# A change to a kernel

A Trainium2 kernel in raw Bass for eight cores. Each change is traced through the code before it is run; then its result is given, and at the end why.

## The inputs

From the reference program:

~~~python
kernel_name = 'mk_prb_d1_jaxref_4096_d99dc6'
def setup_inputs(seed: int = 0):
    np.random.seed(seed)
    _w = jnp.asarray
    def _L0_attn_setup():
        import jax, jax.numpy as jnp
        import numpy as np
        import math
        NUM_HEADS = 32
        HEAD_DIM = 128
        HIDDEN = NUM_HEADS * HEAD_DIM
        BATCH = 2
        SEQ = 2048
        def _alibi_slopes(n_heads):
            closest_pow2 = 2 ** math.floor(math.log2(n_heads))
            base = 2.0 ** (-2.0 ** (-(math.log2(closest_pow2) - 3)))
            slopes = [base ** i for i in range(1, closest_pow2 + 1)]
            if closest_pow2 != n_heads:
                extra_base = 2.0 ** (-2.0 ** (-(math.log2(2 * closest_pow2) - 3)))
                n_extra = min(closest_pow2, n_heads - closest_pow2)
                slopes += [extra_base ** i for i in range(1, 2 * n_extra + 1, 2)]
            return jnp.asarray(slopes, dtype=jnp.float32)
        key = jax.random.key(seed)
        k1, k2, k3, k4 = jax.random.split(key, 4)
        hidden_states = jax.random.normal(k1, (BATCH, SEQ, HIDDEN), dtype=jnp.float32)
        Wq = jax.random.normal(k2, (HIDDEN, HIDDEN), dtype=jnp.float32) * 0.02
        Wkv = jax.random.normal(k3, (HIDDEN, 2 * HEAD_DIM), dtype=jnp.float32) * 0.02
        Wo = jax.random.normal(k4, (HIDDEN, HIDDEN), dtype=jnp.float32) * 0.02
        return {'hidden_states': hidden_states, 'Wq': Wq, 'Wkv': Wkv, 'Wo': Wo}
    _L0_attn_in = _L0_attn_setup()
    def _L0_ffn_setup():
        import jax, jax.numpy as jnp
        import numpy as np
        BLOCK = 32
        key = jax.random.key(seed)
        k1, k2, k3 = jax.random.split(key, 3)
        B, S, I, O = (2, 2048, 4096, 4096)
        A = jax.random.normal(k1, (B, S, I), dtype=jnp.float32)
        w_q = jax.random.randint(k2, (O, I), 0, 255, dtype=jnp.int32)
        scales = jax.random.uniform(k3, (O, I // BLOCK), dtype=jnp.float32) * 0.05
        return {'A': A, 'w_q': w_q, 'scales': scales}
    _L0_ffn_in = _L0_ffn_setup()
    _d = {
        "L0_attn_hidden_states": _L0_attn_in["hidden_states"],
        "L0_attn_Wq": _L0_attn_in["Wq"],
        "L0_attn_Wkv": _L0_attn_in["Wkv"],
        "L0_attn_Wo": _L0_attn_in["Wo"],
        "L0_ffn_w_q": _L0_ffn_in["w_q"],
        "L0_ffn_scales": _L0_ffn_in["scales"],
    }
    _x0 = _d["L0_attn_hidden_states"]
    _d["L0_attn_hidden_states"] = jax.random.normal(jax.random.fold_in(jax.random.key(seed), 1), (4, 2048, 4096), dtype=_x0.dtype)
    del _x0
    return _d
~~~

## The kernel

This version passes the check below.

~~~python
import math
from contextlib import ExitStack
import numpy as np
import ml_dtypes
import concourse.bass as bass
import concourse.mybir as mybir
from concourse.bass_utils import run_bass_kernel_spmd
F32 = mybir.dt.float32
BF16 = mybir.dt.bfloat16
I32 = mybir.dt.int32
AF = mybir.ActivationFunctionType
ALU = mybir.AluOpType
B, S, D = 4, 2048, 4096
NH, HD = 32, 128
NT = 16
NOB = D // 128
ATT_SCALE = 1.0 / math.sqrt(HD)
BIG = 3.0e38
def _alibi_slopes(n_heads):
    cp2 = 2 ** math.floor(math.log2(n_heads))
    base = 2.0 ** (-2.0 ** (-(math.log2(cp2) - 3)))
    slopes = [base ** i for i in range(1, cp2 + 1)]
    if cp2 != n_heads:
        eb = 2.0 ** (-2.0 ** (-(math.log2(2 * cp2) - 3)))
        ne = min(cp2, n_heads - cp2)
        slopes += [eb ** i for i in range(1, 2 * ne + 1, 2)]
    return slopes
SLOPES = [float(s) for s in _alibi_slopes(NH)]
def pos_of(j):
    return 3 - j if j < 4 else j
def j_at(p):
    return 3 - p if p < 4 else p
def key_slot(t):
    return 2 * j_at(t) if t < 8 else 2 * (t - 8) + 1
def load_blocks(half):
    return [2 * j_at(p) + half for p in range(8)] + [2 * i + 1 - half for i in range(8)]
ORDER = [7, 0, 6, 1, 5, 2, 4, 3]
ITEMS = [(h, j) for h in range(NH) for j in ORDER]
NI = len(ITEMS)
LAG = 5
NORM = 2
def chunks_of(j):
    n = 256 * (j + 1)
    return [(0, n)] if n <= 1024 else [(0, 1024), (1024, n)]
def on_pe(j):
    return j == 7
CH0 = [0]
for _h, _j in ITEMS:
    CH0.append(CH0[-1] + len(chunks_of(_j)))
NCH = CH0[NI]
P_OFF = [256 * sum(_j + 1 for _j in ORDER[:_i]) for _i in range(8)]
NGR = 2 * NH
def group_count(g):
    return 2 * (g // 8 + (1 if g % 8 > ORDER.index(7) else 0))
Q_FILL = {4: [(0, 0)], 6: [(1, 0)], 8: [(0, 1)], 9: [(1, 1)], 10: [(2, 0)], 11: [(2, 1)],
          12: [(3, 0)], 13: [(3, 1)], 15: [(4, 0)], 16: [(4, 1)]}
NH1 = 5
QG = []
for _t in range(NT + 1):
    QG += Q_FILL.get(_t, [])
NQ1 = len(QG)
QG += [(h, qc) for h in range(NH1, NH) for qc in range(2)]
QIDX = {g: i for i, g in enumerate(QG)}
PAIR = 9
QSTEPS = (len(QG) - NQ1) // 2 * PAIR
def q_done(h):
    return max(QIDX[(h, 0)], QIDX[(h, 1)]) + 1
def q_upto(g):
    if g < 0:
        return 0
    p, r = g // PAIR, g % PAIR + 1
    return min((len(QG) - NQ1) * 32, 64 * p + (r * 8 if r <= 4 else 32 + (r - 4) * 32 // 5))
FF0 = QSTEPS + 4
NSTEP = NI + LAG + 1
def f_upto(g):
    if g < NI:
        return max(0, (g + 1 - FF0) * 32 // (NI - FF0))
    return 32 + (g + 1 - NI) * 32 // (NSTEP - NI)
def build_rel(half):
    out = np.zeros((128, 2048), dtype=np.float64)
    qi = np.arange(128)[:, None]
    for s in range(16):
        off = (s // 2 * 2 + half if s % 2 == 0 else s // 2 * 2 + 1 - half) * 128
        k = off + np.arange(128)[None, :] - (14 + half) * 128 - qi
        out[:, s * 128:(s + 1) * 128] = np.where(k <= 0, k, -1e30)
    return out.astype(np.float32)
SCRATCH = 8192
BASE = SCRATCH + 128
O_XNT = BASE
O_QAT = O_XNT + 65536
O_KT = O_QAT + 65536
O_VT = O_KT + 4096
O_WQ = O_VT + 4096
O_R = O_WQ + 16384
O_SB = O_R + 8192
O_PB = O_SB + 12288
O_PT = O_PB + 18432
O_SM = O_PT + 18432
def build_nc():
    nc = bass.Bass("TRN2", target_bir_lowering=False, dynamic_dma_scratch_size=SCRATCH)
    x_d = nc.dram_tensor("x", [S, D], F32, kind="ExternalInput").ap()
    xT_d = nc.dram_tensor("xT", [D, 1024], F32, kind="ExternalInput").ap()
    wq_d = nc.dram_tensor("wq", [NH, 128, 32 * 128], F32, kind="ExternalInput").ap()
    wkv_d = nc.dram_tensor("wkv", [128, 32 * 256], F32, kind="ExternalInput").ap()
    wo_d = nc.dram_tensor("wo", [NOB, 128, 32 * 128], F32, kind="ExternalInput").ap()
    wqi_d = nc.dram_tensor("wqi", [NOB, 128, 32 * 128], I32, kind="ExternalInput").ap()
    scales_d = nc.dram_tensor("scales", [128, D], F32, kind="ExternalInput").ap()
    ident_d = nc.dram_tensor("ident", [128, 128], F32, kind="ExternalInput").ap()
    rel_d = nc.dram_tensor("rel", [128, 2048], F32, kind="ExternalInput").ap()
    out_d = nc.dram_tensor("out", [D, 1024], F32, kind="ExternalOutput").ap()
    at = nc.alloc_sbuf_tensor_at
    xnt = at("xnt", [128, 32 * 1024], BF16, offset=O_XNT)
    qat = at("qat", [128, NH * 1024], BF16, offset=O_QAT)
    kt = at("kt", [128, 2048], BF16, offset=O_KT)
    vt = at("vt", [128, 2048], BF16, offset=O_VT)
    wqs = at("wqs", [128, 2 * D], BF16, offset=O_WQ)
    xblk = at("xblk", [128, 3 * D], F32, offset=O_QAT + 8 * 2048)
    xn_tm = at("xn_tm", [128, 2 * D], BF16, offset=O_R)
    wkvb = at("wkvb", [128, 32 * 256], BF16, offset=O_R + 16384)
    xnto = at("xnto", [128, 2 * D], BF16, offset=O_R + 32768)
    knat = at("knat", [128, 2 * 128], BF16, offset=O_R + 49152)
    rel = at("rel_s", [128, 2048], F32, offset=O_R)
    sb = at("sb", [128, 3072], F32, offset=O_SB)
    pb = at("pb", [128, 36 * 256], BF16, offset=O_PB)
    pt = at("pt", [128, 18 * 512], BF16, offset=O_PT)
    wit = [at("wit0", [128, D], BF16, offset=O_WQ), at("wit1", [128, D], BF16, offset=O_R),
           at("wit2", [128, D], BF16, offset=O_PB)]
    wot = [at("wot0", [128, D], BF16, offset=O_WQ + 8192), at("wot1", [128, D], BF16, offset=O_SB),
           at("wot2", [128, D], BF16, offset=O_PT), at("wot3", [128, D], BF16, offset=O_PT + 8192)]
    xo = [at("xo0", [128, 1024], F32, offset=O_SB + 8192), at("xo1", [128, 1024], F32, offset=O_PB + 8192),
          at("xo2", [128, 1024], F32, offset=O_KT)]
    ident = at("ident_s", [128, 128], BF16, offset=O_SM)
    sct = at("sct", [128, 3 * 128], F32, offset=O_SM + 256)
    lnst = at("lnst", [128, 2 * 48], F32, offset=O_SM + 1792)
    lnag = at("lnag", [128, 2 * 2], F32, offset=O_SM + 2176)
    lnmv = at("lnmv", [128, 2 * 4], F32, offset=O_SM + 2208)
    mx = at("mx", [128, 8 * 2], F32, offset=O_SM + 2240)
    sm = at("sm", [128, 8], F32, offset=O_SM + 2304)
    rc = at("rc", [128, 8], F32, offset=O_SM + 2336)
    with ExitStack() as stk:
        sem = lambda name: stk.enter_context(nc.semaphore(name))
        ld = [sem(f"ld{i}") for i in range(3)]
        ident_ld = sem("ident_ld")
        wkv_ld = sem("wkv_ld")
        rel_ld = sem("rel_ld")
        sc_ld = [sem(f"sc_ld{i}") for i in range(3)]
        wq_ld = [sem(f"wq_ld{i}") for i in range(2)]
        wo_ld = [sem(f"wo_ld{i}") for i in range(4)]
        wi_ld = [sem(f"wi_ld{i}") for i in range(3)]
        xt_ld = [sem(f"xt_ld{i}") for i in range(3)]
        so = [sem(f"so{i}") for i in range(3)]
        ln_step = sem("ln_step")
        ln_var = sem("ln_var")
        ln_std = sem("ln_std")
        ln_ok = sem("ln_ok")
        xn_ok = sem("xn_ok")
        tr_ok = sem("tr_ok")
        xe_ok = sem("xe_ok")
        kv_ok = sem("kv_ok")
        ke_ok = sem("ke_ok")
        kt_ok = sem("kt_ok")
        kte_ok = sem("kte_ok")
        q_ok = sem("q_ok")
        qa_ok = sem("qa_ok")
        sc_ok = sem("sc_ok")
        mx_ok = sem("mx_ok")
        ex_ok = sem("ex_ok")
        rc_ok = sem("rc_ok")
        pn_ok = sem("pn_ok")
        pt_ok = sem("pt_ok")
        px_ld = [sem(f"px_ld{i}") for i in range(8)]
        pe_ok = sem("pe_ok")
        av_ok = sem("av_ok")
        ao_ok = sem("ao_ok")
        d0_ok = sem("d0_ok")
        dq_ok = sem("dq_ok")
        of_ok = sem("of_ok")
        oo_ok = sem("oo_ok")
        cmb_ok = sem("cmb_ok")
        st1 = ExitStack()
        en = st1.enter_context
        psKV = en(nc.psum_tensor("psKV", [128, 1024], F32))
        psKT = en(nc.psum_tensor("psKT", [128, 1024], BF16))
        en(nc.psum_tensor("ps_pad", [128, 512], F32))
        psT = en(nc.psum_tensor("psT", [128, 2048], BF16))
        psV = en(nc.psum_tensor("psV", [128, 512], F32))
        psQ = en(nc.psum_tensor("psQ", [128, 512], F32))
        st1.close()
        st2 = ExitStack()
        psS = st2.enter_context(nc.psum_tensor("psS", [128, 2048], F32))
        psP = st2.enter_context(nc.psum_tensor("psP", [128, 1024], BF16))
        psQ2 = st2.enter_context(nc.psum_tensor("psQ2", [128, 512], F32))
        st2.close()
        st3 = ExitStack()
        psE = st3.enter_context(nc.psum_tensor("psE", [128, 4096], F32))
        st3.close()
        def q_bank(i):
            if i < NQ1:
                return psV if i % 2 == 1 else psQ
            return psQ2 if i % 2 == 1 else psQ
        def p_slice(g, n):
            p0 = P_OFF[g % 8]
            return pb[:, p0:p0 + n]
        def pt_blocks(j):
            n = 2 * j + 2
            if j >= 4:
                return bass.AP(pt, (j - 4) * 128, [[18 * 512, 128], [512, n], [1, 128]])
            return bass.AP(pt, 17 * 512 + (3 - j) * 128, [[18 * 512, 128], [-512, n], [1, 128]])
        def s_slice(g, a, b):
            s0 = 0 if g % 2 == 0 else 2048
            return sb[:, s0 + a:s0 + b]
        def e_bank(ob, half):
            bank = ((7, 1), (2, 3))[ob % 2][half]
            return psE[:, bank * 512:(bank + 1) * 512]
        def sync_program(e):
            for t in range(NT):
                if t >= 3:
                    e.wait_ge(xn_ok, t - 2)
                s = 2 - t % 3
                e.dma_start(out=xblk[:, s * D:(s + 1) * D], in_=x_d[t * 128:(t + 1) * 128, :]).then_inc(ld[t % 3], 16)
            for ob in range(3):
                e.dma_start(out=sct[:, ob * 128:(ob + 1) * 128],
                            in_=scales_d[:, ob * 128:(ob + 1) * 128]).then_inc(sc_ld[ob], 16)
            e.wait_ge(tr_ok, 4 * 15)
            e.dma_start(out=rel[:], in_=rel_d).then_inc(rel_ld, 16)
            for g, (h, j) in enumerate(ITEMS):
                if on_pe(j):
                    continue
                e.wait_ge(pn_ok, g + 1)
                if h >= 1:
                    e.wait_ge(av_ok, 2 * h - 1 if j >= 4 else 2 * h)
                e.dma_start_transpose(out=pt_blocks(j), in_=p_slice(g, 256 * (j + 1))).then_inc(px_ld[g % 8], 16)
            for ob in range(NOB + 1):
                if ob < NOB:
                    if ob >= 3:
                        e.wait_ge(so[ob % 3], 16 * (ob // 3))
                    if ob == 0:
                        e.wait_ge(ex_ok, NI)
                    if ob == 1:
                        e.wait_ge(pt_ok, NGR)
                        for i in range(8):
                            if not on_pe(ORDER[i]):
                                e.wait_ge(px_ld[i], 16 * NH)
                    if ob == 2:
                        e.wait_ge(sc_ok, NCH)
                    e.dma_start(out=xo[ob % 3][:], in_=xT_d[ob * 128:(ob + 1) * 128, :]).then_inc(xt_ld[ob % 3], 16)
                    if ob + 3 < NOB:
                        if ob == 0:
                            e.wait_ge(d0_ok, 4)
                        else:
                            e.wait_ge(dq_ok, ob)
                        e.dma_start(out=sct[:, (ob % 3) * 128:(ob % 3 + 1) * 128],
                                    in_=scales_d[:, (ob + 3) * 128:(ob + 4) * 128]).then_inc(sc_ld[ob % 3], 16)
                if ob >= 1:
                    o = ob - 1
                    e.wait_ge(cmb_ok, 2 * (o + 1))
                    e.dma_start(out=out_d[o * 128:(o + 1) * 128, :], in_=xo[o % 3][:]).then_inc(so[o % 3], 16)
            for i in range(3):
                e.wait_ge(so[i], 16 * ((NOB - i + 2) // 3))
        def gpsimd_program(e):
            e.dma_start(out=ident[:], in_=ident_d).then_inc(ident_ld, 16)
            e.wait_ge(ld[0], 16)
            e.dma_start(out=wkvb[:], in_=wkv_d).then_inc(wkv_ld, 16)
            e.wait_ge(ld[2], 16)
            for h in range(NH):
                if h >= 2:
                    e.wait_ge(q_ok, q_done(h - 2))
                e.dma_start(out=wqs[:, (h % 2) * D:(h % 2 + 1) * D], in_=wq_d[h]).then_inc(wq_ld[h % 2], 16)
            e.wait_ge(q_ok, q_done(NH - 2))
            e.dma_start(out=wit[0][:], in_=wqi_d[0]).then_inc(wi_ld[0], 16)
            e.wait_ge(q_ok, q_done(NH - 1))
            e.dma_start(out=wot[0][:], in_=wo_d[0]).then_inc(wo_ld[0], 16)
            e.wait_ge(mx_ok, NCH)
            e.dma_start(out=wit[1][:], in_=wqi_d[1]).then_inc(wi_ld[1], 16)
            e.wait_ge(ex_ok, NI)
            e.dma_start(out=wot[1][:], in_=wo_d[1]).then_inc(wo_ld[1], 16)
            e.wait_ge(pt_ok, NGR)
            for i in range(8):
                if not on_pe(ORDER[i]):
                    e.wait_ge(px_ld[i], 16 * NH)
            e.dma_start(out=wit[2][:], in_=wqi_d[2]).then_inc(wi_ld[2], 16)
            e.wait_ge(av_ok, 2 * NH)
            for ob in range(2, 4):
                e.dma_start(out=wot[ob][:], in_=wo_d[ob]).then_inc(wo_ld[ob], 16)
            for ob in range(3, NOB):
                e.wait_ge(of_ok, ob - 2)
                e.dma_start(out=wit[ob % 3][:], in_=wqi_d[ob]).then_inc(wi_ld[ob % 3], 16)
                if ob + 1 < NOB:
                    e.wait_ge(oo_ok, ob - 2)
                    e.dma_start(out=wot[(ob + 1) % 4][:], in_=wo_d[ob + 1]).then_inc(wo_ld[(ob + 1) % 4], 16)
        def vector_program(e):
            def ln_stats(t):
                s, b2 = 2 - t % 3, t % 2
                e.wait_ge(ld[t % 3], 16 * (t // 3 + 1))
                for c in range(8):
                    ins = e.bn_stats(lnst[:, b2 * 48 + c * 6:b2 * 48 + (c + 1) * 6],
                                     xblk[:, s * D + c * 512:s * D + (c + 1) * 512])
                ins.then_inc(ln_step, 1)
                e.wait_ge(ln_step, 3 * t + 1)
                if t >= 2:
                    e.wait_ge(xn_ok, t - 1)
                e.bn_aggr(lnag[:, b2 * 2:(b2 + 1) * 2], lnst[:, b2 * 48:(b2 + 1) * 48]).then_inc(ln_step, 1)
                e.wait_ge(ln_step, 3 * t + 2)
                e.tensor_scalar(lnmv[:, b2 * 4:b2 * 4 + 1], lnag[:, b2 * 2 + 1:b2 * 2 + 2],
                                1e-5, None, ALU.add).then_inc(ln_var, 1)
                e.wait_ge(ln_std, t + 1)
                e.reciprocal(lnmv[:, b2 * 4 + 2:b2 * 4 + 3], lnmv[:, b2 * 4 + 1:b2 * 4 + 2]).then_inc(ln_step, 1)
                e.wait_ge(ln_step, 3 * t + 3)
                e.scalar_tensor_tensor(lnmv[:, b2 * 4 + 3:b2 * 4 + 4], lnag[:, b2 * 2:b2 * 2 + 1], -1.0,
                                       lnmv[:, b2 * 4 + 2:b2 * 4 + 3], ALU.mult, ALU.mult).then_inc(ln_ok, 1)
            def kv_evict(t):
                e.wait_ge(kv_ok, t + 1)
                if t >= 2:
                    e.wait_ge(kt_ok, t - 1)
                k0 = t % 2 * 512
                s = key_slot(t)
                e.tensor_copy(knat[:, t % 2 * 128:(t % 2 + 1) * 128], psKV[:, k0:k0 + 128])
                e.tensor_copy(vt[:, s * 128:(s + 1) * 128], psKV[:, k0 + 128:k0 + 256]).then_inc(ke_ok, 1)
            def kt_evict(t):
                s = key_slot(t)
                e.wait_ge(kt_ok, t + 1)
                e.tensor_copy(kt[:, s * 128:(s + 1) * 128], psKT[:, t % 2 * 128:(t % 2 + 1) * 128]).then_inc(kte_ok, 1)
            ln_stats(0)
            for t in range(NT + 1):
                if t + 1 < NT:
                    ln_stats(t + 1)
                if t >= 2:
                    kt_evict(t - 2)
                if t >= 1:
                    kv_evict(t - 1)
            kt_evict(NT - 1)
            def row_min(g, k):
                h, j = ITEMS[g]
                c = CH0[g] + k
                a, b = chunks_of(j)[k]
                n = 256 * (j + 1)
                e.wait_ge(sc_ok, c + 1)
                if k == 0 and g >= 2:
                    e.wait_ge(ex_ok, g - 1)
                if c == 0:
                    e.wait_ge(rel_ld, 16)
                if k == 1:
                    e.wait_ge(mx_ok, c)
                prev = BIG if k == 0 else mx[:, g % 8 * 2:g % 8 * 2 + 1]
                e.tensor_tensor_reduce(s_slice(g, a, b), psS[:, c % 2 * 1024:c % 2 * 1024 + b - a],
                                       rel[:, 2048 - n + a:2048 - n + b], -SLOPES[h], prev, ALU.add, ALU.min,
                                       mx[:, g % 8 * 2 + k:g % 8 * 2 + k + 1]).then_inc(mx_ok, 1)
            def row_reciprocal(g):
                e.wait_ge(ex_ok, g + 1)
                e.reciprocal(rc[:, g % 8:g % 8 + 1], sm[:, g % 8:g % 8 + 1]).then_inc(rc_ok, 1)
            def normalise(g):
                n = 256 * (ITEMS[g][1] + 1)
                e.wait_ge(rc_ok, g + 1)
                e.tensor_scalar(p_slice(g, n), p_slice(g, n), rc[:, g % 8:g % 8 + 1], None,
                                ALU.mult).then_inc(pn_ok, 1)
            def dequant_part(k):
                e.wait_ge(wi_ld[0], 16)
                e.wait_ge(sc_ld[0], 16)
                w = wit[0][:, k * 1024:(k + 1) * 1024].rearrange("p (t c) -> p t c", c=128)
                sc = bass.AP(sct, 0, [[3 * 128, 128], [0, 8], [1, 128]])
                e.scalar_tensor_tensor(w, w, 128.0, sc, ALU.subtract, ALU.mult).then_inc(d0_ok, 1)
            for g in range(NSTEP):
                if g < NI:
                    row_min(g, 0)
                if NORM <= g < NI + NORM:
                    row_reciprocal(g - NORM)
                if g < NI and len(chunks_of(ITEMS[g][1])) == 2:
                    row_min(g, 1)
                if NORM <= g < NI + NORM:
                    normalise(g - NORM)
                if QSTEPS <= g < QSTEPS + 4:
                    dequant_part(g - QSTEPS)
            def dequant(ob):
                b3 = ob % 3
                e.wait_ge(wi_ld[b3], 16 * (ob // 3 + 1))
                e.wait_ge(sc_ld[b3], 16 * (ob // 3 + 1))
                w = wit[b3][:].rearrange("p (t c) -> p t c", c=128)
                sc = bass.AP(sct, b3 * 128, [[3 * 128, 128], [0, 32], [1, 128]])
                e.scalar_tensor_tensor(w, w, 128.0, sc, ALU.subtract, ALU.mult).then_inc(dq_ok, 1)
            def combine(ob, half):
                xt = xo[ob % 3][:, half * 512:(half + 1) * 512]
                if ob == 0:
                    e.wait_ge(oo_ok, 1)
                else:
                    e.wait_ge(of_ok, ob + 1)
                e.wait_ge(xt_ld[ob % 3], 16 * (ob // 3 + 1))
                e.tensor_tensor(xt, e_bank(ob, half), xt, ALU.add).then_inc(cmb_ok, 1)
            dequant(1)
            for ob in range(NOB):
                if ob + 2 < NOB:
                    dequant(ob + 2)
                combine(ob, 0)
                combine(ob, 1)
        def scalar_program(e):
            def std(t):
                b2 = t % 2
                e.wait_ge(ln_var, t + 1)
                e.activation(lnmv[:, b2 * 4 + 1:b2 * 4 + 2], lnmv[:, b2 * 4:b2 * 4 + 1], AF.Sqrt).then_inc(ln_std, 1)
            def normed(t):
                s, b2 = 2 - t % 3, t % 2
                e.wait_ge(ln_ok, t + 1)
                if t >= 2:
                    e.wait_ge(tr_ok, 4 * (t - 1))
                e.activation(xn_tm[:, b2 * D:(b2 + 1) * D], xblk[:, s * D:(s + 1) * D], AF.Identity,
                             bias=lnmv[:, b2 * 4 + 3:b2 * 4 + 4], scale=lnmv[:, b2 * 4 + 2:b2 * 4 + 3]
                             ).then_inc(xn_ok, 1)
            def q_evict(h, qc):
                i = QIDX[(h, qc)]
                e.wait_ge(q_ok, i + 1)
                e.mul(qat[:, h * 1024 + qc * 512:h * 1024 + (qc + 1) * 512], q_bank(i)[:],
                      ATT_SCALE / SLOPES[h]).then_inc(qa_ok, 1)
            std(0)
            normed(0)
            for t in range(NT + 1):
                if t < NT:
                    if t >= 10:
                        e.wait_ge(kv_ok, t - 1)
                    for gr in range(4):
                        if gr == 3 and t + 1 < NT:
                            std(t + 1)
                        e.wait_ge(tr_ok, t * 4 + gr + 1)
                        if t < 8:
                            dst = bass.AP(xnt, (gr * 8) * 1024 + t * 128, [[32 * 1024, 128], [1024, 8], [1, 128]])
                        else:
                            dst = bass.AP(xnto, t % 2 * D + gr * 1024, [[2 * D, 128], [128, 8], [1, 128]])
                        e.copy(dst, psT[:, gr % 2 * 1024:(gr % 2 + 1) * 1024].rearrange("p (i c) -> p i c", c=128)
                               ).then_inc(xe_ok, 1)
                    if t + 1 < NT:
                        normed(t + 1)
                for h, qc in Q_FILL.get(t, []):
                    q_evict(h, qc)
            def exps(g):
                h, j = ITEMS[g]
                n = 256 * (j + 1)
                k = len(chunks_of(j)) - 1
                e.wait_ge(mx_ok, CH0[g + 1])
                if g >= 8:
                    if on_pe(j):
                        e.wait_ge(pt_ok, group_count(g))
                    else:
                        e.wait_ge(px_ld[g % 8], 16 * (g // 8))
                e.activation(p_slice(g, n), s_slice(g, 0, n), AF.Exp, bias=mx[:, g % 8 * 2 + k:g % 8 * 2 + k + 1],
                             scale=-1.0, accum_out=sm[:, g % 8:g % 8 + 1]).then_inc(ex_ok, 1)
            def pt_evict(g, k):
                h, j = ITEMS[g]
                i = group_count(g) + k
                e.wait_ge(pt_ok, i + 1)
                if k == 0 and h >= 1:
                    e.wait_ge(av_ok, 2 * h - 1)
                e.copy(bass.AP(pt, k * 8 * 512 + (j - 4) * 128, [[18 * 512, 128], [512, 8], [1, 128]]),
                       psP[:].rearrange("p (i c) -> p i c", c=128)).then_inc(pe_ok, 1)
            def av_evict(i):
                h, lo = i // 2, i % 2
                q0 = h * 1024 + (0 if lo else 512)
                e.wait_ge(av_ok, i + 1)
                e.copy(qat[:, q0:q0 + 512], psV[:]).then_inc(ao_ok, 1)
            for g in range(NSTEP):
                for i in range(NQ1, len(QG)):
                    if q_upto(g - 2) < (i - NQ1 + 1) * 32 <= q_upto(g - 1):
                        q_evict(*QG[i])
                for k in range(2):
                    if 0 <= g - LAG - k < NI and on_pe(ITEMS[g - LAG - k][1]):
                        pt_evict(g - LAG - k, k)
                if g < NI:
                    exps(g)
                if g >= 8 and g % 8 == LAG - 1:
                    av_evict(2 * (g // 8 - 1))
                if g >= 8 and g % 8 == LAG:
                    av_evict(2 * (g // 8 - 1) + 1)
        def tensor_program(e):
            def q_matmul(i, dt):
                h, qc = QG[i]
                if dt == 0:
                    e.wait_ge(wq_ld[h % 2], 16 * (h // 2 + 1))
                    if NQ1 > i >= 2:
                        e.wait_ge(qa_ok, i - 1)
                    if NQ1 <= i < NQ1 + 2:
                        e.wait_ge(qa_ok, NQ1)
                    if i == NQ1 + 1:
                        e.wait_ge(xe_ok, 4 * NT)
                    if i >= NQ1 + 2:
                        e.wait_ge(qa_ok, i - 1)
                w0 = h % 2 * D + dt * 128
                ins = e.matmul(q_bank(i)[:], wqs[:, w0:w0 + 128],
                               xnt[:, dt * 1024 + qc * 512:dt * 1024 + (qc + 1) * 512],
                               start=(dt == 0), stop=(dt == 31))
                if dt == 31:
                    ins.then_inc(q_ok, 1)
            def x_transposes(t, gr):
                gid = t * 4 + gr
                if gr == 0:
                    e.wait_ge(xn_ok, t + 1)
                if gid == 0:
                    e.wait_ge(ident_ld, 16)
                if gid >= 2:
                    e.wait_ge(xe_ok, gid - 1)
                for i in range(8):
                    x0 = t % 2 * D + (gr * 8 + i) * 128
                    ins = e.transpose(psT[:, gid % 2 * 1024 + i * 128:gid % 2 * 1024 + (i + 1) * 128],
                                      xn_tm[:, x0:x0 + 128], ident[:])
                ins.then_inc(tr_ok, 1)
            def k_transpose(t):
                e.wait_ge(ke_ok, t + 1)
                if t >= 2:
                    e.wait_ge(kte_ok, t - 1)
                e.transpose(psKT[:, t % 2 * 128:(t % 2 + 1) * 128], knat[:, t % 2 * 128:(t % 2 + 1) * 128],
                            ident[:]).then_inc(kt_ok, 1)
            def kv_product(t, d0, d1):
                if d0 == 0:
                    e.wait_ge(xe_ok, 4 * (t + 1))
                    if t == 0:
                        e.wait_ge(wkv_ld, 16)
                    if t >= 2:
                        e.wait_ge(ke_ok, t - 1)
                for dt in range(d0, d1):
                    if t < 8:
                        lhsT = xnt[:, dt * 1024 + t * 128:dt * 1024 + (t + 1) * 128]
                    else:
                        lhsT = xnto[:, t % 2 * D + dt * 128:t % 2 * D + (dt + 1) * 128]
                    ins = e.matmul(psKV[:, t % 2 * 512:t % 2 * 512 + 256], lhsT, wkvb[:, dt * 256:(dt + 1) * 256],
                                   start=(dt == 0), stop=(dt == 31))
                if d1 == 32:
                    ins.then_inc(kv_ok, 1)
            for t in range(NT + 1):
                if t < NT:
                    x_transposes(t, 0)
                    x_transposes(t, 1)
                if t >= 2:
                    k_transpose(t - 2)
                if t >= 1:
                    kv_product(t - 1, 0, 10)
                if t < NT:
                    x_transposes(t, 2)
                if t >= 1:
                    kv_product(t - 1, 10, 20)
                if t < NT:
                    x_transposes(t, 3)
                if t >= 1:
                    kv_product(t - 1, 20, 32)
                for h, qc in Q_FILL.get(t, []):
                    for dt in range(32):
                        if t == NT and dt == 20:
                            k_transpose(NT - 1)
                        q_matmul(QIDX[(h, qc)], dt)
            def scores(g):
                h, j = ITEMS[g]
                p0 = h * 1024 + pos_of(j) * 128
                if g % 8 == 0:
                    e.wait_ge(qa_ok, q_done(h))
                if g == 0:
                    e.wait_ge(kte_ok, NT)
                for k, (a, b) in enumerate(chunks_of(j)):
                    c = CH0[g] + k
                    if c >= 2:
                        e.wait_ge(mx_ok, c - 1)
                    for k0 in range(a, b, 512):
                        k1 = min(b, k0 + 512)
                        ins = e.matmul(psS[:, c % 2 * 1024 + k0 - a:c % 2 * 1024 + k1 - a], qat[:, p0:p0 + 128],
                                       kt[:, k0:k1], start=True, stop=True)
                    ins.then_inc(sc_ok, 1)
            def p_transposes(g, k):
                gid = group_count(g) + k
                e.wait_ge(pn_ok, g + 1)
                e.wait_ge(xe_ok, 4 * NT)
                if gid >= 1:
                    e.wait_ge(pe_ok, gid)
                for i in range(8):
                    kb = k * 8 + i
                    ins = e.transpose(psP[:, i * 128:(i + 1) * 128],
                                      p_slice(g, 2048)[:, kb * 128:(kb + 1) * 128], ident[:])
                ins.then_inc(pt_ok, 1)
            def by_v(i):
                h, lo = i // 2, i % 2
                for k in range(8):
                    if ORDER[k] >= 4 and not lo or ORDER[k] < 4 and lo:
                        if on_pe(ORDER[k]):
                            e.wait_ge(pe_ok, 2 * (h + 1))
                        else:
                            e.wait_ge(px_ld[k], 16 * (h + 1))
                if i >= 1:
                    e.wait_ge(ao_ok, i)
                nkb = 8 if lo else 16
                for kb in range(nkb):
                    if lo:
                        w = (4 - kb // 2) * 128
                        rhs, o0 = pt[:, (17 - kb) * 512:(17 - kb) * 512 + w], 0
                    else:
                        o0 = max(0, kb // 2 - 4) * 128
                        rhs, w = pt[:, kb * 512 + o0:(kb + 1) * 512], 512 - o0
                    ins = e.matmul(psV[:, o0:o0 + w], vt[:, kb * 128:(kb + 1) * 128], rhs,
                                   start=(kb == 0), stop=(kb == nkb - 1))
                ins.then_inc(av_ok, 1)
            def f_matmul(ob, dt, half, first, final):
                return e.matmul(e_bank(ob, half), wit[ob % 3][:, dt * 128:(dt + 1) * 128],
                                xnt[:, dt * 1024 + half * 512:dt * 1024 + (half + 1) * 512], start=first, stop=final)
            for g in range(NSTEP):
                if g < NI:
                    scores(g)
                if g >= 8 and g % 8 == LAG - 1:
                    by_v(2 * (g // 8 - 1))
                if g >= 8 and g % 8 == LAG:
                    by_v(2 * (g // 8 - 1) + 1)
                for k in range(2):
                    if 0 <= g - LAG - k < NI and on_pe(ITEMS[g - LAG - k][1]):
                        p_transposes(g - LAG - k, k)
                for m in range(q_upto(g - 1) if g else 0, q_upto(g)):
                    q_matmul(NQ1 + m // 32, m % 32)
                for m in range(f_upto(g - 1), f_upto(g)):
                    if m == 0:
                        e.wait_ge(d0_ok, 4)
                        e.wait_ge(qa_ok, len(QG))
                    if m == 32:
                        e.wait_ge(mx_ok, NCH)
                    ins = f_matmul(0, m % 32, m // 32, m % 32 == 0, False)
                    if m == 63:
                        ins.then_inc(of_ok, 1)
            for ob in range(NOB):
                e.wait_ge(wo_ld[ob % 4], 16 * (ob // 4 + 1))
                if ob == 0:
                    e.wait_ge(ao_ok, 2 * NH)
                if ob == 1:
                    e.wait_ge(mx_ok, NCH)
                if ob >= 2:
                    e.wait_ge(cmb_ok, 2 * (ob - 1))
                for h in range(NH):
                    for half in range(2):
                        ins = e.matmul(e_bank(ob, half), wot[ob % 4][:, h * 128:(h + 1) * 128],
                                       qat[:, h * 1024 + half * 512:h * 1024 + (half + 1) * 512],
                                       start=(ob > 0 and h == 0), stop=(ob == 0 and h == NH - 1))
                ins.then_inc(oo_ok, 1)
                if ob == 0:
                    continue
                e.wait_ge(dq_ok, ob)
                for dt in range(32):
                    for half in range(2):
                        ins = f_matmul(ob, dt, half, False, dt == 31)
                ins.then_inc(of_ok, 1)
        with nc.Block() as block:
            block.sync(sync_program)
            block.gpsimd(gpsimd_program)
            block.vector(vector_program)
            block.scalar(scalar_program)
            block.tensor(tensor_program)
    mybir.codegen_inst_isa_subclasses(nc)
    return nc
def _feature_order():
    return np.arange(D).reshape(128, 32).T.reshape(-1)
def _tiled(w, cols):
    runs = w.shape[1] // cols
    return np.ascontiguousarray(w.reshape(128, 32, runs, cols).transpose(2, 0, 1, 3)).reshape(runs, 128, 32 * cols)
def kernel(L0_attn_hidden_states, L0_attn_Wq, L0_attn_Wkv, L0_attn_Wo,
           L0_ffn_w_q, L0_ffn_scales):
    x = np.asarray(L0_attn_hidden_states, dtype=np.float32)
    wq = _tiled(np.asarray(L0_attn_Wq, dtype=np.float32), 128)
    wkv = _tiled(np.asarray(L0_attn_Wkv, dtype=np.float32), 256)[0]
    wo = np.asarray(L0_attn_Wo, dtype=np.float32)
    wo = np.ascontiguousarray(wo.reshape(NH, 128, NOB, 128).transpose(2, 1, 0, 3)).reshape(NOB, 128, NH * 128)
    wqi = _tiled(np.asarray(L0_ffn_w_q, dtype=np.int32).T, 128)
    scales = np.ascontiguousarray(np.asarray(L0_ffn_scales, dtype=np.float32).T)
    nc = build_nc()
    in_maps = []
    for c in range(8):
        b, half = c // 2, c % 2
        perm = np.concatenate([np.arange(t * 128, (t + 1) * 128) for t in load_blocks(half)])
        in_maps.append({
            "x": np.ascontiguousarray(x[b][perm][:, _feature_order()]),
            "xT": np.ascontiguousarray(x[b][perm[:1024]].T),
            "wq": wq, "wkv": wkv, "wo": wo, "wqi": wqi, "scales": scales,
            "ident": np.eye(128, dtype=np.float32),
            "rel": build_rel(half),
        })
    res = run_bass_kernel_spmd(nc, in_maps, core_ids=list(range(8)))
    out = np.empty((B, S, D), dtype=np.float32)
    for c in range(8):
        b, half = c // 2, c % 2
        oc = np.asarray(res.results[c]["out"], dtype=np.float32)
        for i, t in enumerate(load_blocks(half)[:8]):
            out[b, t * 128:(t + 1) * 128, :] = oc[:, i * 128:(i + 1) * 128].T
    return out
~~~

## The check

Each version is built for the chip and then run in the instruction-level simulator with its race detector on. The run must end, and the outputs must be finite and agree with the reference within bounds. A version can fail by a data race, a semaphore race, a deadlock, NaN or inf, wrong values, a read of memory that it has not written, or a refusal by the build. The simulator fills memory that was never written with NaN and refuses most reads of bytes that still belong to an earlier tile.

## Change 1, to the kernel above

~~~diff
--- before.py
+++ after.py
@@ -52,8 +52,8 @@
 NGR = 2 * NH
 def group_count(g):
     return 2 * (g // 8 + (1 if g % 8 > ORDER.index(7) else 0))
-Q_FILL = {4: [(0, 0)], 6: [(1, 0)], 8: [(0, 1)], 9: [(1, 1)], 10: [(2, 0)], 11: [(2, 1)],
-          12: [(3, 0)], 13: [(3, 1)], 15: [(4, 0)], 16: [(4, 1)]}
+Q_FILL = {4: [(0, 0)], 5: [(1, 0)], 8: [(0, 1)], 9: [(1, 1)], 10: [(2, 0)], 11: [(2, 1)],
+          12: [(3, 0)], 13: [(3, 1)], 14: [(4, 0)], 16: [(4, 1)]}
 NH1 = 5
 QG = []
 for _t in range(NT + 1):
@@ -63,6 +63,8 @@
 QIDX = {g: i for i, g in enumerate(QG)}
 PAIR = 9
 QSTEPS = (len(QG) - NQ1) // 2 * PAIR
+def q_tile(h):
+    return max(t for t in Q_FILL for f, _ in Q_FILL[t] if f == h)
 def q_done(h):
     return max(QIDX[(h, 0)], QIDX[(h, 1)]) + 1
 def q_upto(g):
@@ -259,13 +261,31 @@
                 e.wait_ge(so[i], 16 * ((NOB - i + 2) // 3))
         def gpsimd_program(e):
             e.dma_start(out=ident[:], in_=ident_d).then_inc(ident_ld, 16)
-            e.wait_ge(ld[0], 16)
-            e.dma_start(out=wkvb[:], in_=wkv_d).then_inc(wkv_ld, 16)
-            e.wait_ge(ld[2], 16)
-            for h in range(NH):
+            def wq_load(h):
                 if h >= 2:
                     e.wait_ge(q_ok, q_done(h - 2))
                 e.dma_start(out=wqs[:, (h % 2) * D:(h % 2 + 1) * D], in_=wq_d[h]).then_inc(wq_ld[h % 2], 16)
+            def normed(t):
+                s, b2 = 2 - t % 3, t % 2
+                e.wait_ge(ln_ok, t + 1)
+                if t >= 2:
+                    e.wait_ge(tr_ok, 4 * (t - 1))
+                e.tensor_scalar(xn_tm[:, b2 * D:(b2 + 1) * D], xblk[:, s * D:(s + 1) * D],
+                                lnmv[:, b2 * 4 + 2:b2 * 4 + 3], lnmv[:, b2 * 4 + 3:b2 * 4 + 4], ALU.mult, ALU.add
+                                ).then_inc(xn_ok, 1)
+            e.wait_ge(ld[0], 16)
+            e.dma_start(out=wkvb[:], in_=wkv_d).then_inc(wkv_ld, 16)
+            for t in range(NT):
+                normed(t)
+                if t == 2:
+                    wq_load(0)
+                    wq_load(1)
+                for h in range(2, NH1 + 2):
+                    if q_tile(h - 2) + 1 == t:
+                        wq_load(h)
+            for h in range(2, NH):
+                if h >= NH1 + 2 or q_tile(h - 2) + 1 >= NT:
+                    wq_load(h)
             e.wait_ge(q_ok, q_done(NH - 2))
             e.dma_start(out=wit[0][:], in_=wqi_d[0]).then_inc(wi_ld[0], 16)
             e.wait_ge(q_ok, q_done(NH - 1))
@@ -396,28 +416,17 @@
                 b2 = t % 2
                 e.wait_ge(ln_var, t + 1)
                 e.activation(lnmv[:, b2 * 4 + 1:b2 * 4 + 2], lnmv[:, b2 * 4:b2 * 4 + 1], AF.Sqrt).then_inc(ln_std, 1)
-            def normed(t):
-                s, b2 = 2 - t % 3, t % 2
-                e.wait_ge(ln_ok, t + 1)
-                if t >= 2:
-                    e.wait_ge(tr_ok, 4 * (t - 1))
-                e.activation(xn_tm[:, b2 * D:(b2 + 1) * D], xblk[:, s * D:(s + 1) * D], AF.Identity,
-                             bias=lnmv[:, b2 * 4 + 3:b2 * 4 + 4], scale=lnmv[:, b2 * 4 + 2:b2 * 4 + 3]
-                             ).then_inc(xn_ok, 1)
             def q_evict(h, qc):
                 i = QIDX[(h, qc)]
                 e.wait_ge(q_ok, i + 1)
                 e.mul(qat[:, h * 1024 + qc * 512:h * 1024 + (qc + 1) * 512], q_bank(i)[:],
                       ATT_SCALE / SLOPES[h]).then_inc(qa_ok, 1)
             std(0)
-            normed(0)
             for t in range(NT + 1):
                 if t < NT:
                     if t >= 10:
                         e.wait_ge(kv_ok, t - 1)
                     for gr in range(4):
-                        if gr == 3 and t + 1 < NT:
-                            std(t + 1)
                         e.wait_ge(tr_ok, t * 4 + gr + 1)
                         if t < 8:
                             dst = bass.AP(xnt, (gr * 8) * 1024 + t * 128, [[32 * 1024, 128], [1024, 8], [1, 128]])
@@ -425,8 +434,6 @@
                             dst = bass.AP(xnto, t % 2 * D + gr * 1024, [[2 * D, 128], [128, 8], [1, 128]])
                         e.copy(dst, psT[:, gr % 2 * 1024:(gr % 2 + 1) * 1024].rearrange("p (i c) -> p i c", c=128)
                                ).then_inc(xe_ok, 1)
-                    if t + 1 < NT:
-                        normed(t + 1)
                 for h, qc in Q_FILL.get(t, []):
                     q_evict(h, qc)
             def exps(g):
~~~

### Trace

1. The hunks, in order.
   - `Q_FILL`: (1,0) moves from tile 6 to 5, and (4,0) from 15 to 14. This touches the order of `QG`, `q_ok`, `qa_ok` and the banks psQ/psV.
   - New helper `q_tile(h)`: the last fill tile of head h.
   - `gpsimd_program`: adds `wq_load` and a `normed(t)` built on `tensor_scalar` (reads xblk and lnmv, writes xn_tm, increments `xn_ok`). It interleaves the weight loads with the tiles and drops `e.wait_ge(ld[2], 16)`.
   - `scalar_program`: deletes the definition of `normed`, the call `normed(0)`, the calls `normed(t + 1)`, and also `if gr == 3 and t + 1 < NT: std(t + 1)`.

2. `Q_FILL`. Does the order of `QG` change? Before: (0,0),(1,0),(0,1),(1,1),(2,0),(2,1),(3,0),(3,1),(4,0),(4,1). Sorted by the new tiles 4,5,8,9,10,11,12,13,14,16, the list is identical, so `QIDX`, `q_done` and the bank parity hold. Group (1,0) at tile 5 reads xnt columns 0..511, which are blocks 0..3. In that trip `kv_product(4, ...)` has already waited for `xe_ok` ≥ 20, which covers tiles 0..4. Group (4,0) reads the same columns. The moves are covered.

3. Weight loads. `q_tile` gives 8, 9, 11, 13, 16 for heads 0..4. Load 2 is therefore issued after `normed(9)`, load 3 after `normed(10)`, load 4 after `normed(12)` and load 5 after `normed(14)`. Load 6 has 16+1 ≥ NT and falls to the tail loop with 7..31. Each head is loaded exactly once, and loads of one parity stay in order.
   - Can a load block the normalisation that it depends on? Load 2 waits for `q_ok` ≥ 3, which is group (0,1) at tile 8. TensorE's trip 8 needs tile 8's transposes and nothing after `normed(9)`, so that wait can be met once the pipeline runs that far.
   - Load 5 waits for `q_done(3)` = 8, finished in trip 13, before tile 15 is needed. No cycle starts here.

4. The dropped `ld[2]` wait. The wqs area at O_WQ is disjoint from xblk, which starts 16384 bytes into qat, so that wait guarded no bytes of wqs. The load itself is awaited by `wq_ld` in `q_matmul`.

5. The new `tensor_scalar` on GpSimd. Operands: xblk (F32, SBUF), two [128,1] F32 scalars, xn_tm (BF16, SBUF). None is in PSUM, which is what the Trainium skill's PSUM page forbids to GpSimd. The arithmetic is x·lnmv[2] + lnmv[3], the same affine that the removed activation computed with scale lnmv[2] and bias lnmv[3].
   - Data readiness: `ln_ok` ≥ t+1 comes from the last Vector instruction of `ln_stats(t)`, which itself follows `e.wait_ge(ln_step, 3 * t + 3)` on the reciprocal. Tile data were awaited by Vector through `ld`. Both scalars and xblk are ordered before the read.
   - Reuse of xn_tm: `tr_ok` ≥ 4·(t−1) holds until tile t−2's transposes are done. Reuse of xblk: sync still waits for `xn_ok` ≥ t−2. Reuse of lnmv: Vector waits for `xn_ok` ≥ t−1 before `bn_aggr`.
   - The bytes are protected by semaphores that travel with the function.

6. Removed blocks in `scalar_program`. The `normed` waits reappear on GpSimd. What of `std`? Its body is `e.wait_ge(ln_var, t + 1)`, an `activation` with `AF.Sqrt` into lnmv[1], and `.then_inc(ln_std, 1)`. Before, it ran for t = 0 (`std(0)`) and for t+1 = 1..15 at `gr == 3`, 16 increments in all. After, the only remaining call is `std(0)`. The new `normed` contains no square root, and no added line calls `std` or increments `ln_std`. The final value of `ln_std` is therefore 1.

7. Who waits on `ln_std`? In `ln_stats(t)` on Vector: `e.wait_ge(ln_std, t + 1)`, just before `reciprocal`. By hand:
   - t = 0: the `tensor_scalar` raises `ln_var` to 1, `std(0)` raises `ln_std` to 1, the wait for 1 passes, and `ln_ok` becomes 1.
   - GpSimd `normed(0)` runs and `xn_ok` = 1. TensorE makes tile 0's four transpose groups; ScalarE evicts them, `xe_ok` = 4.
   - Vector enters trip t = 0 and calls `ln_stats(1)`. Tile 1 is in xblk slot 1 by `ld[1]` = 16. `ln_step` reaches 5, `ln_var` reaches 2, and the wait asks for `ln_std` ≥ 2. It stands at 1.

8. Could anything release it? GpSimd stands at `normed(1)`, waiting for `ln_ok` ≥ 2, which follows the blocked reciprocal. TensorE in trip 1 waits in `x_transposes(1, 0)` for `xn_ok` ≥ 2. ScalarE, after tile 0, goes to trip 1 and waits for `tr_ok` ≥ 5. Sync has loaded tiles 0..2, plus tile 3 once `xn_ok` = 1, and then waits for `xn_ok` ≥ 2. None of the five queues holds an earlier instruction that adds to `ln_std`. All stand for ever.

9. Does some other failure come sooner? Up to that point the accesses are tile 0's chain and `ln_stats(1)` up to its `ln_std` wait (steps 5 and 7), the ident and wkvb loads, and xblk tiles 0..3. The load of tile 3 into slot 2 waits for `xn_ok` ≥ 1, which is after GpSimd and Vector finished with slot 2. PsT's two halves alternate under `xe_ok`. No unordered pair appears in this prefix, and nothing has read unwritten bytes, since the reciprocal for tile 1 never starts. For operand rules, the new instruction breaks none stated.

10. Weighing. The missing `std(1)`..`std(15)` stops Vector at its second tile on every schedule; it depends on no timing. The reordering of `Q_FILL` and the weight loads would hold if the pipeline ran. The forecast is a hang: Vector waiting for `ln_std` ≥ 2 with only one increment in the program.

Verdict before the run: it deadlocks (chance of passing: 2 in 100).

### Result

The version deadlocked.

~~~text
DeadlockException: Deadlock detected!
simulate(): machine quiescent with 5 timeline(s) still parked — deadlock:
  Core 0: DVE is stuck at I-1252 (EventSemaphore, just before kernel.py:327): ln_std (Sem126) is 1 and must be >= 2. Everything found on this core that adds to it has run; ACT I-4077 (Activation, kernel.py:418) is the last in program order.
  Core 0: SP is stuck at I-83 (EventSemaphore, just before kernel.py:222): xn_ok (Sem128) is 1 and must be >= 2. PL I-981 (TensorScalarPtr, kernel.py:273) would add 1, but comes 1 instruction after I-980, where PL is stuck; 14 more instructions would add to it.
  Core 0: PL is stuck at I-980 (EventSemaphore, just before kernel.py:273): ln_ok (Sem127) is 1 and must be >= 2. DVE I-1255 (TensorScalarPtr, kernel.py:329) would add 1, but comes 3 instructions after I-1252, where DVE is stuck; 14 more instructions would add to it.
  Core 0: PE is stuck at I-5425 (EventSemaphore, just before kernel.py:506): xn_ok (Sem128) is 1 and must be >= 2. PL I-981 (TensorScalarPtr, kernel.py:273) would add 1, but comes 1 instruction after I-980, where PL is stuck; 14 more instructions would add to it.
  Core 0: ACT is stuck at I-4086 (EventSemaphore, just before kernel.py:435): tr_ok (Sem129) is 4 and must be >= 5. PE I-5434 (Matmult, kernel.py:506) would add 1, but comes 9 instructions after I-5425, where PE is stuck; 59 more instructions would add to it.
~~~

## Trying a fix

Steps 6 and 7 found this: the change deleted the `std(t + 1)` call beside the moved `normed` calls, so `ln_std` gets one increment, from `std(0)` (kernel.py:418), while DVE at I-1252 needs 2. The repair restores the 15 calls at their old place, before the last eviction's `tr_ok` wait.

~~~diff
--- before.py
+++ after.py
@@ -428,4 +428,6 @@
                         e.wait_ge(kv_ok, t - 1)
                     for gr in range(4):
+                        if gr == 3 and t + 1 < NT:
+                            std(t + 1)
                         e.wait_ge(tr_ok, t * 4 + gr + 1)
                         if t < 8:
~~~

`ln_std` reaches 16, one increment per tile, so every Vector wait for t + 1 can be met. The risk is the GpSimd queue behind it: load 2 waits for `q_ok` 3 after `normed(9)`, and trip 8 produces that; loads 3, 4 and 5 need trips 9, 11 and 13, after `normed` 10, 12 and 14. Buffer reuse stays ordered by `xn_ok` and `tr_ok`. A build refusal or an overlooked race remains possible but unlikely. Chance of passing: 90 in 100.

The patched version passed the check.

The run confirms that restoring the `std(t + 1)` calls ends the deadlock and that no second fault lay behind it in this check; the patched version was not run on a chip. The patch cures the fault and keeps the move of `normed`. It gives up no part of the change except the deletion of those lines. By the waits in the code, an earlier `gr` in the same trip should also have served. No hunk was tested alone.

## Why change 1 failed

The deciding rule comes from the code and the message: a wait for a count that no instruction can reach never ends. Before the change, ScalarE called `std` once for each tile, one tile ahead of the evictions, which matched Vector's wait in `ln_stats`. A chip would hang too, because the Trainium skill's page on debugging hangs names unsatisfiable semaphore waits as a cause. That is not run.

The trace in hindsight. The forecast was right, by the true cause. Step 6 decided it by counting the calls of `std`, step 7 placed the stop at tile 1, and step 8 named the other four parked waits. The patched version also contains what steps 2 to 5 cleared: the new `Q_FILL`, the interleaved weight loads, the dropped `ld[2]` wait and the GpSimd `tensor_scalar`. Its pass agrees with those steps for the check, as a whole and not hunk by hunk.

To carry over. When a stage moves to another engine and lines around its old calls are deleted, count for each semaphore the increments that remain against the largest value still waited for, including helpers such as `std` that were not meant to move.
